# A change to a kernel

A Trainium2 kernel in raw Bass. Each change is traced through the code before it is run; then its result is given, and at the end why.

## The inputs

From the reference program:

~~~python
kernel_name = 'mk_decoder_preln_d1_seqx_r4_682b52'
~~~

The reference program's inputs, by name, type and shape:

~~~text
x: float32 [8, 512, 256]
ctx_1024: float32 [8, 64, 256]
mask_BxSxS2_if1: int32 [8, 512, 64]
L0_attn_w_qkv: float32 [768, 256]
L0_attn_w_out: float32 [256, 256]
L0_xattn_Wq: float32 [256, 256]
L0_xattn_bq: float32 [256]
L0_xattn_Wk: float32 [256, 256]
L0_xattn_bk: float32 [256]
L0_xattn_Wv: float32 [256, 256]
L0_xattn_bv: float32 [256]
L0_xattn_Wo: float32 [256, 256]
L0_xattn_bo: float32 [256]
L0_ffn_Wqkv: float32 [768, 256]
L0_ffn_bqkv: float32 [768]
L0_ffn_Wo: float32 [256, 256]
L0_ffn_bo: float32 [256]
L0_ffn_g1: float32 [256]
L0_ffn_be1: float32 [256]
L0_ffn_g2: float32 [256]
L0_ffn_be2: float32 [256]
L0_ffn_Wg: float32 [8, 256]
L0_ffn_W1: float32 [8, 256, 1024]
L0_ffn_b1: float32 [8, 1024]
L0_ffn_W2: float32 [8, 1024, 256]
L0_ffn_b2: float32 [8, 256]
~~~

## The kernel

This version passes the check below. Parts that the changes do not touch are left out, as marked.

~~~python
from contextlib import ExitStack
from itertools import islice
import concourse.bass as bass
from concourse import mybir
F32 = mybir.dt.float32
BF16 = mybir.dt.bfloat16
I32 = mybir.dt.int32
U32 = mybir.dt.uint32
ALU = mybir.AluOpType
ACT = mybir.ActivationFunctionType
AX = mybir.AxisListType
P = 128
B, S, D = 8, 512, 256
KD = D // P
TILES = S // P
HEADS, HD = 16, 16
WINDOW, PREFIX = 128, 16
CTX = 64
PAIRS = HEADS // 2
PARTS = 6
SPLIT_ROWS = PARTS * HD
SHIFT_ROWS = SPLIT_ROWS + 2
STACKS = ((0, 0, 3), (3, 1, 2), (5, 2, 1))
EPS = 1e-5
QK_SCALE = HD ** -0.5
GROUP = 4
GROUPS = HEADS // GROUP
HEAD_COLS = 3 * 256 + 128
# ... lines 29 to 34 stand in the diff
        self.per, self.ahead = per, ahead
    def count(self, n, k):
        return n * self.per + (k + self.ahead)
    def next(self, n, k):
        return self.count(n, self.per + k)
def group_heads(g):
    return range(GROUP * g, GROUP * g + GROUP)
def wait_apart(eng, passed, sem, value):
    eng.wait_ge(sem, value)
    eng.sem_inc(passed.sem, 1)
def layernorm_statistics(nc, dve, x, stats, moments, passed, sig_stats, sig_moments, n):
    for c in range(TILES):
        nc.vector.bn_stats(stats[:, c, :], x[:, c, :]).then_inc(sig_stats.sem, 1)
    wait_apart(dve, passed, sig_stats.sem, sig_stats.count(n, TILES))
    for c in range(TILES):
        nc.vector.bn_aggr(moments[:, c, :], stats[:, c, :]).then_inc(sig_moments.sem, 1)
def layernorm_rstd(nc, pool, moments, veps, eps, half, rstd, sig_moments, sig_veps, sig_rstd, n):
    pool.wait_ge(sig_moments.sem, sig_moments.count(n, TILES))
    nc.gpsimd.tensor_tensor(veps[:, :], moments[:, :, 1], eps, ALU.add).then_inc(sig_veps.sem, 1)
    pool.wait_ge(sig_veps.sem, sig_veps.count(n, 1))
    nc.gpsimd.tensor_tensor(rstd[:, :], veps[:, :], half, ALU.pow).then_inc(sig_rstd.sem, 1)
# ... lines 56 to 66 left out
CROSS_MAX, WINDOW_MAX = 2 * TILES, 30
EARLY_MAX = 4
EARLY_BEFORE_S2 = min(EARLY_MAX, 1)
SCORE_MAX = CROSS_MAX + WINDOW_MAX
# ... lines 71 to 73 left out
WINDOW_ORDER = [(c, j) for half in range(2) for c in range(TILES) for j in range(8) if j // (2 if c == 0 else 4) == half]
HALF_FILLS = len(WINDOW_ORDER) // 2
WINDOW_ORDER[-2:-2] = [(2, 8), (3, 8)]
PROJECTIONS = ("q0", "k0", "q1", "k1")
def attention_program(nc, t, mem, later_loads):
    ctx = ExitStack()
    with ctx:
        def sb(name, shape, dt=F32):
            return ctx.enter_context(nc.sbuf_tensor(name, shape, dt))
        def signal(name, per, ahead=0):
            return Signal(ctx, nc, name, per, ahead)
        def cross_signal(name, per, ahead=0):
            return Signal(ctx, nc, name, per, ahead - per)
# ... lines 87 to 93 stand in the diff
        w_qkv = sb("w_qkv", [P, KD, 3 * D])
        w_out = sb("w_out", [P, KD, D])
        w_q2 = sb("w_q2", [P, KD, D])
        w_k2 = sb("w_k2", [P, KD, D])
# ... lines 98 to 104 left out
        half = sb("half", [P, TILES])
# ... lines 106 to 117 left out
        xT = sb("xT", [P, KD, S])
        parts = sb("parts", [P, 3, 4, S], BF16)
        rest = sb("rest", [P, 4, S])
        q_rows = sb("q_rows", [SHIFT_ROWS, HEADS, S], BF16)
        k_rows = sb("k_rows", [SHIFT_ROWS, HEADS, S], BF16)
        v_ones = sb("v_ones", [P, TILES, HEADS, 32])
        v_prefix = sb("v_prefix", [P, HEADS, 32])
        top = sb("top", [P, TILES, HEADS])
        top_prefix = sb("top_prefix", [P, 2, HEADS])
        top2 = sb("top2", [P, TILES, HEADS])
        shift = sb("shift", [P, TILES, P], BF16)
        shiftT = sb("shiftT", [P, S], BF16)
        shift2, shiftT2 = shift, shiftT
        probs = sb("probs", [P, 2, GROUP_COLS])
        rden = sb("rden", [P, S])
        sums = sb("sums", [P, 2, S])
        rsum = sb("rsum", [P, 2, TILES, GROUP, 1])
        heads_out = sb("heads_out", [P, TILES, D])
        xn2 = heads_out
        oT = sb("oT", [P, KD, S])
        oT2 = sb("oT2", [P, KD, S])
# ... lines 139 to 146 left out
        k2_rows = sb("k2_rows", [SHIFT_ROWS, HEADS, CTX], BF16)
# ... lines 148 to 152 left out
        ps_max = mem["ps_a"]
# ... lines 154 to 158 left out
        consts_set = signal("consts_set", 0)
# ... lines 160 to 185 left out
        max_full = signal("max_full", SCORE_MAX, EARLY_MAX - CROSS_MAX)
        max_free = signal("max_free", SCORE_MAX, 2 + EARLY_MAX - CROSS_MAX)
# ... lines 188 to 190 left out
        shiftT_ready = signal("shiftT_ready", 1)
        shift_stacked = signal("shift_stacked", 32)
        shift2_hi = cross_signal("shift2_hi", 1)
        shift2_ready = cross_signal("shift2_ready", 1)
# ... lines 195 to 200 stand in the diff
        heads_ready = signal("heads_ready", GROUPS)
        oT_ready = cross_signal("oT_ready", KD)
        out2_recip = cross_signal("out2_recip", KD)
        oT2_ready = cross_signal("oT2_ready", KD)
# ... lines 205 to 225 left out
        passed = signal("waits_passed_vector", 0)
        pool_passed = signal("waits_passed_pool", 0)
# ... lines 228 to 240 left out
        def early_max(n, f):
            lacking = CROSS_MAX if isinstance(n, int) and n == -1 else 0
            return SCORE_MAX - EARLY_MAX + f + lacking
        def window_max(n, f):
            late = f - EARLY_MAX
            if isinstance(n, int) and n == 0:
                return CROSS_MAX + late
            return late
        def cross_max(n, f):
            return (0 if isinstance(n, int) and n == B else WINDOW_MAX) - EARLY_MAX + f
        def exp_window(n, g):
            first = isinstance(n, int) and n == 0
            return 9 * g + (CROSS_EXP if first or g >= GROUPS // 2 else 0)
# ... lines 254 to 285 left out
        with nc.Block() as block:
            @block.sync
            def _(sp):
                n_const = 0
                def const(dst, src):
                    nonlocal n_const
                    sp.dma_start(dst, src).then_inc(consts_loaded.sem, 16)
                    n_const += 1
                def load_x(m):
                    sp.dma_start(x_in[:, :, :], t["x"][m].rearrange("(c p) d -> p c d", p=P)).then_inc(x_loaded.sem, 16)
                load_x(0)
                sp.dma_start(identf[:, :], t["c_identity"]).then_inc(first_loaded.sem, 16)
                for k in range(KD):
# ... lines 299 to 305 stand in the diff
                const(ctx_rows[:, :], t["c_ctx_rows"])
                for dst, src in ((w_out, "w_outT"), (w_q2, "w_q2T"), (w_k2, "w_k2T"), (w_v2, "w_v2T"), (w_o2, "w_o2T")):
                    const(dst[:, :, :], t[src].rearrange("(k p) n -> p k n", p=P))
                const(b_q2[:, :], t["b_q2"])
                const(b_k2[:, :], t["b_k2"])
                const(b_v2[:, :], t["b_v2"].partition_broadcast(P))
                const(b_o2[:, :], t["b_o2"].partition_broadcast(P))
                assert n_const == N_CONST
                def store_part(dst, src, stored):
                    sp.dma_start(dst.rearrange("r h s -> h r s"), src).then_inc(stored.sem, 16)
                def stack_rows(dst, src, repeat, loaded):
# ... lines 317 to 323 left out
                def store_front(n, tile):
                    heads = slice(8 * tile, 8 * tile + 8)
# ... lines 326 to 330 left out
                def stack_front(n, tile):
                    heads = slice(8 * tile, 8 * tile + 8)
                    if not (isinstance(n, int) and n == -1):
                        wait_apart(sp, sp_passed, exp_full.sem, exp_full.count(n, exp_window(n, GROUPS // KD * (tile + 1) - 1) + 9))
# ... lines 335 to 337 left out
                def split_context_queries(n):
                    for tile in range(KD):
                        heads = slice(8 * tile, 8 * tile + 8)
# ... lines 341 to 343 left out
                    for tile in range(KD):
                        heads = slice(8 * tile, 8 * tile + 8)
                        sp.wait_ge(q2_stored[tile].sem, q2_stored[tile].count(n, 16 * 3))
                        stack_rows(q2_rows[:, heads, :], t["ctx_q_parts"][:, :, heads, :], True, q2_loaded[tile])
                def stack_shift2(n):
                    sp.wait_ge(shiftT2_ready.sem, shiftT2_ready.count(n, 1))
                    for part in range(2):
                        sp.dma_start(q2_rows[SPLIT_ROWS + part:SPLIT_ROWS + part + 1, :, :],
                                     shiftT2[part * HEADS:(part + 1) * HEADS, :]).then_inc(shift2_stacked.sem, 16)
                def split_context_keys(n):
# ... lines 354 to 357 left out
                    wait_apart(sp, sp_passed, exp_full.sem, exp_full.count(n, exp_window(n, GROUPS // 2)))
# ... lines 359 to 362 left out
                def iteration(n, last):
# ... lines 364 to 366 left out
                    for rep in range(2):
                        sp.dma_start(ctx_in[rep * CTX:(rep + 1) * CTX, :], t["ctx"][n]).then_inc(ctx_loaded.sem, 16)
# ... lines 369 to 376 left out
                    sp.dma_start(mask_in[:, :, :], tiles_of(t["mask"][n])).then_inc(mask_loaded.sem, 16)
# ... lines 378 to 380 left out
                    for part in range(2):
                        sp.dma_start(q_rows[SPLIT_ROWS + part:SPLIT_ROWS + part + 1, :, :],
                                     shiftT[part * HEADS:(part + 1) * HEADS, :]).then_inc(shift_stacked.sem, 16)
# ... lines 384 to 401 left out
                for dst, src in later_loads:
                    sp.dma_start(dst, src).then_inc(later_loaded.sem, 16)
# ... lines 404 to 412 left out
            def _(pool):
                nc.gpsimd.memset(half[:, :], -0.5).then_inc(consts_set.sem, 1)
                nc.gpsimd.memset(eps[:, :], EPS).then_inc(consts_set.sem, 1)
                def low_parts(n, tiles):
                    for j in tiles:
                        pool.wait_ge(part_mid.sem, part_mid.next(n, j + 1))
                        nc.gpsimd.tensor_tensor(parts[:, 2, j, :], rest[:, j, :], parts[:, 1, j, :],
# ... lines 420 to 425 stand in the diff
                        pool.wait_ge(ln2_done.sem, ln2_done.count(n, TILES))
                        nc.gpsimd.tensor_tensor(x1[:, :, :], x1[:, :, :],
                                                b_o2[:, :].unsqueeze(1).broadcast_to([P, TILES, D]),
                                                ALU.add).then_inc(x1b_ready.sem, 1)
                        for tile in range(KD):
# ... lines 431 to 454 stand in the diff
                low_parts(-1, range(4))
                iteration(0, cross=False)
                with pool.Fori(1, B - 1) as n:
                    iteration(n)
                iteration(B - 1, last=True)
                iteration(B, window=False)
            @block.vector
            def _(dve):
                def ln_first(m):
                    dve.wait_ge(x_loaded.sem, x_loaded.count(m, 16))
                    layernorm_statistics(nc, dve, x_in, stats, moments, passed, ln_stats, ln_moments, m)
                    layernorm_apply(nc, dve, x_in, xn, moments, rstd, ln_rstd, ln_done, m)
                def split_rest(n, tiles):
                    for j in tiles:
# ... lines 469 to 471 left out
                                                       ALU.mult, ALU.subtract).then_inc(part_rest.sem, 1)
                def prefix_values(n):
                    ps = work_take(dve, n, "vg")
# ... lines 475 to 505 stand in the diff
                    dve.wait_ge(hi.sem, hi.count(n, 1))
                    nc.vector.scalar_tensor_tensor(out[:, :, HEADS:2 * HEADS], tops[:, :, :], -1.0,
                                                   out[:, :, 0:HEADS], ALU.mult, ALU.subtract
                                                   ).then_inc(ready.sem, 1)
                def normalise_heads(n, g):
# ... lines 511 to 514 left out
                    cols = slice(GROUP * HD * g, GROUP * HD * (g + 1))
# ... lines 516 to 524 left out
                def residual(n, names, base, out, sig):
                    for i, name in enumerate(names):
                        ps = work_take(dve, n, name)
                        nc.vector.tensor_tensor(out[:, 2 * i:2 * i + 2, :], ps.rearrange("p (c d) -> p c d", c=2),
                                                base[:, 2 * i:2 * i + 2, :], ALU.add).then_inc(sig.sem, 1)
                def context_query_rest(n, tile):
                    ps = work_take(dve, n, f"q2_{tile}")
                    dve.wait_ge(q2_hi.sem, q2_hi.count(n, tile + 1))
                    nc.vector.scalar_tensor_tensor(q2_rest[:, tile, :], ps, b_q2s[:, tile:tile + 1], q2_parts[:, 0, tile, :],
                                                   ALU.add, ALU.subtract).then_inc(q2_left.sem, 1)
                def context_key_rest(n):
                    ps = work_take(dve, n, "k2")
                    dve.wait_ge(k2_hi.sem, k2_hi.count(n, KD))
                    for tile in range(KD):
                        nc.vector.scalar_tensor_tensor(k2_rest[:, tile, :], ps[:, tile * CTX:(tile + 1) * CTX],
                                                       b_k2[:, tile:tile + 1], k2_parts[:, 0, tile, :],
                                                       ALU.add, ALU.subtract).then_inc(k2_left.sem, 1)
                def context_values(n):
                    ps = work_take(dve, n, "v2")
                    nc.vector.tensor_tensor(v2[:, :], ps[:, 0:D], b_v2[:, :], ALU.add).then_inc(v2_biased.sem, 1)
                    dve.wait_ge(v2_biased.sem, v2_biased.count(n, 1))
                    nc.vector.tensor_tensor(v2pair[:, :], v2[:, :], ctx_rows[:, :], ALU.mult).then_inc(v2_ready.sem, 1)
                def iteration(n, window=True, cross=True, last=False):
# ... lines 548 to 575 left out
                    if window:
# ... lines 577 to 581 left out
                        dve.wait_ge(max_free.sem, max_free.count(n, window_max(n, WINDOW_MAX)))
# ... lines 583 to 615 left out
                dve.sem_inc(max_free.sem, 2)
# ... lines 617 to 619 left out
                dve.wait_ge(consts_set.sem, 7)
# ... lines 621 to 627 left out
            def _(act):
                def copy_out(n, name, sig, pieces):
                    ps = work_take(act, n, name)
                    for out, src in pieces(ps):
                        nc.scalar.activation(out, src, ACT.Copy).then_inc(sig.sem, 1)
                def features(n, k):
                    copy_out(n, f"xT{k}", xT_ready, lambda ps: [(xT[:, k, :], ps)])
                def high_part(n, j):
                    ps = work_take(act, n, PROJECTIONS[j])
                    nc.scalar.activation(parts[:, 0, j, :], ps, ACT.Copy,
                                         scale=QK_SCALE if j % 2 == 0 else 1.0).then_inc(part_hi.sem, 1)
# ... lines 639 to 641 left out
                def shift_rows(n, name, out, sig):
                    ps = work_take(act, n, name)
                    nc.scalar.activation(out[:, :], ps.bitcast(BF16)[:, 0:S], ACT.Copy).then_inc(sig.sem, 1)
                def exps(n, user, fills):
                    for f, (lo, width) in fills:
                        act.wait_ge(exp_full.sem, exp_full.count(n, f + 1))
                        nc.scalar.activation(probs[:, user % 2, lo:lo + width], ps_exp[:, f % 2, 0:width],
                                             ACT.Exp).then_inc(exp_done.sem, 1)
# ... lines 650 to 666 left out
                def iteration(n, window=True, cross=True, last=False):
# ... lines 668 to 673 left out
                    if cross:
                        for k in range(KD):
                            copy_out(n, f"xT2_{k}", xT2_ready, lambda ps: [(xT2[:, k, :], ps)])
                        for tile in range(KD):
                            ps = work_take(act, n, f"q2_{tile}")
                            nc.scalar.activation(q2_parts[:, 0, tile, :], ps, ACT.Identity,
                                                 bias=b_q2s[:, tile:tile + 1]).then_inc(q2_hi.sem, 1)
# ... lines 681 to 687 left out
                    for j in range(GROUP + 1):
# ... lines 689 to 693 left out
                        if j == 3 and window:
                            ps = work_take(act, n, "k2")
                            for tile in range(KD):
                                nc.scalar.activation(k2_parts[:, 0, tile, :], ps[:, tile * CTX:(tile + 1) * CTX], ACT.Identity,
                                                     bias=b_k2[:, tile:tile + 1]).then_inc(k2_hi.sem, 1)
# ... lines 699 to 727 left out
                    if window:
                        for g in (2, 3):
                            probs_claim(n, user_window(n, g))
                            for j in range(GROUP + 1):
                                head_exps(n, g, j)
                                if (g, j) == (2, 0) and front:
                                    high_part(n, 3)
                                if (g, j) == (3, 0) and front:
                                    middle_part(n, 3)
                            if g == 3:
# ... lines 738 to 743 stand in the diff
                    for side in range(2):
                        high_part(-1, 2 * tile + side)
                    for side in range(2):
                        middle_part(-1, 2 * tile + side)
                act.wait_ge(consts_set.sem, 7)
                iteration(0, cross=False)
                act.wait_ge(consts_set.sem, 9)
                with act.Fori(1, B - 1) as n:
                    iteration(n)
                iteration(B - 1, last=True)
                iteration(B, window=False)
            @block.tensor
            def _(pe):
# ... lines 757 to 771 left out
                def values(n, i):
                    ps = work_claim(pe, n, f"v{i}")
                    for c in (2 * i, 2 * i + 1):
                        for k in range(KD):
                            mm = nc.tensor.matmul(ps[:, (c % 2) * D:(c % 2 + 1) * D], xT[:, k, c * P:(c + 1) * P],
                                                  w_qkv[:, k, 2 * D:3 * D], start=(k == 0 and c % 2 == 0),
                                                  stop=(k == KD - 1), skip_group_check=True)
                    mm.then_inc(work_full.sem, 1)
                def prefix_values(n):
                    ps = work_claim(pe, n, "vg")
                    for r in range(GROUP):
                        for k in range(KD):
                            mm = nc.tensor.matmul(ps[32 * r:32 * r + 32, 0:D], xT[:, k, 0:32], w_qkv[:, k, 2 * D:3 * D],
                                                  start=(k == 0), stop=(k == KD - 1), skip_group_check=True)
                    mm.then_inc(work_full.sem, 1)
                def max_claim(n, f):
                    pe.wait_ge(max_free.sem, max_free.count(n, f - 1))
# ... lines 789 to 798 stand in the diff
                        pe.wait_ge(loaded.sem, count(n, 16 * 2 * len(STACKS)))
# ... lines 800 to 812 stand in the diff
                            mm = nc.tensor.matmul(ps[:, h * PREFIX:(h + 1) * PREFIX], q_rows[0:SPLIT_ROWS, h, q0:q0 + P],
                                                  k_rows[0:SPLIT_ROWS, h, 0:PREFIX], start=(h == 0), stop=True,
                                                  skip_group_check=True)
                    mm.then_inc(max_full.sem, 1)
                def shift_transposes(n, name, src, ready):
                    ps = work_claim(pe, n, name)
                    pe.wait_ge(ready.sem, ready.count(n, 1))
                    for c in range(TILES):
                        mm = nc.tensor.transpose(ps.bitcast(BF16)[:, c * P:(c + 1) * P], src[:, c, :], ident[:, :])
                    mm.then_inc(work_full.sem, 1)
                def exp_claim(n, f):
                    pe.wait_ge(exp_done.sem, exp_done.count(n, f - 1))
                    return ps_exp[:, f % 2, :]
                def window_shifted(n, g, j):
# ... lines 827 to 839 stand in the diff
                    ps = exp_claim(n, f)
                    nc.tensor.matmul(ps[:, 0:256], ident[:, :], mask_prefix[:, :], start=True, stop=False,
                                     skip_group_check=True)
                    for j, h in enumerate(group_heads(g)):
                        mm = nc.tensor.matmul(ps[32 * j:32 * j + 32, 0:256], k_rows[:, h, 0:32], q_rows[:, h, 256:512],
                                              start=False, stop=True, skip_group_check=True)
                    mm.then_inc(exp_full.sem, 1)
                def window_values(n, g, kt):
                    if kt == 0:
                        if isinstance(n, int) and n == 0:
                            if g >= 2:
                                pe.wait_ge(sums_ready.sem, sums_ready.count(n, g - 1))
                        elif g >= 2:
                            pe.wait_ge(oT2_ready.sem, oT2_ready.count(n, KD))
# ... lines 854 to 859 stand in the diff
                    pr = probs[:, g % 2, :]
                    for j, h in enumerate(group_heads(g)):
                        if kt < TILES:
                            q0, q1 = kt * P, min(kt + 2, TILES) * P
                            lhsT = v_ones[:, kt, h, :]
                            rhs = pr[:, HEAD_COLS * j + 256 * kt:HEAD_COLS * j + 256 * kt + q1 - q0]
                        else:
                            q0, q1 = 256, 512
                            lhsT = v_prefix[:, h, :]
                            rhs = pr[:, GROUP * HEAD_COLS:GROUP * HEAD_COLS + 256]
                        mm = nc.tensor.matmul(ps_out[32 * j:32 * j + 32, g % 2, q0:q1], lhsT, rhs,
# ... lines 871 to 903 left out
                def source_keys(n):
                    ps = work_claim(pe, n, "k2")
                    pe.wait_ge(ctxT_ready.sem, ctxT_ready.count(n, 1))
                    for tile in range(KD):
                        for k in range(KD):
                            mm = nc.tensor.matmul(ps[:, tile * CTX:(tile + 1) * CTX], w_k2[:, k, tile * P:(tile + 1) * P],
                                                  ctxT[:, k, 0, :], start=(tile == 0 and k == 0), stop=(k == KD - 1),
                                                  skip_group_check=True)
# ... lines 912 to 932 left out
                def context_scores(n, tile, query_tiles):
# ... lines 934 to 936 left out
                    for c in query_tiles:
# ... lines 938 to 944 left out
                        for j in range(8):
                            mm = nc.tensor.matmul(ps[:, j * CTX:(j + 1) * CTX], q2_rows[0:SPLIT_ROWS, 8 * tile + j, c * P:(c + 1) * P],
                                                  k2_rows[0:SPLIT_ROWS, 8 * tile + j, :], start=False, stop=True,
                                                  skip_group_check=True)
                        mm.then_inc(max_full.sem, 1)
# ... lines 950 to 960 left out
                def context_values(n, tile, side):
                    if side == 0:
# ... lines 963 to 969 left out
                        pe.wait_ge(exp_done.sem, exp_done.count(n, exp_cross(n, 4 * tile + 3) + 1))
# ... lines 971 to 1101 left out
ROW = 2 * D + 4
NO_TOKEN = float(1 << 20)
E, DF = 8, 1024
KF = DF // P
MH, MD = 4, 64
# ... lines 1107 to 1132 left out
    for name, (shape, dt, src) in shapes.items():
# ... lines 1134 to 1143 left out
def mixing_program(nc, t, mem, consts, keep):
    ctx = ExitStack()
    with ctx:
        def sb(name, shape, dt=F32):
            return ctx.enter_context(nc.sbuf_tensor(name, shape, dt))
        def signal(name, per, ahead=0):
            return Signal(ctx, nc, name, per, ahead)
# ... lines 1151 to 1157 left out
        half = sb("m_half", [P, TILES])
# ... lines 1159 to 1174 left out
        top = sb("m_top", [P, TILES, MH])
        shift = sb("m_shift", [P, TILES, P], BF16)
        shiftT = sb("m_shiftT", [P, S], BF16)
        probs = sb("m_probs", [P, 2, MH * P])
# ... lines 1179 to 1181 left out
        rows = sb("m_rows", [P, TILES, ROW])
        yT = oT
        best = sb("m_best", [P, TILES])
# ... lines 1185 to 1188 left out
        place = sb("m_place", [P, TILES, E])
# ... lines 1190 to 1208 left out
        ps_max, ps_exp, ps_out, ps_work = mem["ps_a"], mem["ps_b"], mem["ps_c"], mem["ps_d"]
        consts_set = signal("m_consts_set", 0)
# ... lines 1211 to 1229 left out
        max_full = signal("m_max_full", TILES)
        max_free = signal("m_max_free", TILES, 2)
# ... lines 1232 to 1235 left out
        exp_done = signal("m_exp_done", TILES, 2)
# ... lines 1237 to 1258 left out
        passed = signal("m_waits_passed_vector", 0)
        pool_passed = signal("m_waits_passed_pool", 0)
# ... lines 1261 to 1287 left out
        with nc.Block() as block:
            @block.sync
            def _(sp):
# ... lines 1291 to 1315 left out
                sp.wait_ge(consts_set.sem, 9)
# ... lines 1317 to 1329 left out
            def _(pool):
                nc.gpsimd.memset(half[:, :], -0.5).then_inc(consts_set.sem, 1)
                nc.gpsimd.memset(eps[:, :], EPS).then_inc(consts_set.sem, 1)
                nc.gpsimd.memset(shift[:, :, :], 0.0).then_inc(consts_set.sem, 1)
                nc.gpsimd.memset(ones16[:, :], 1.0).then_inc(consts_set.sem, 1)
                nc.gpsimd.memset(ones64[:, :], 1.0).then_inc(consts_set.sem, 1)
                nc.gpsimd.memset(kT[:, :, :], 0.0).then_inc(consts_set.sem, 1)
                nc.gpsimd.memset(rows[:, :, 2 * D:ROW], 0.0).then_inc(consts_set.sem, 1)
                nc.gpsimd.memset(filler[:, :], 0.0).then_inc(consts_set.sem, 1)
                pool.wait_ge(consts_set.sem, 8)
                nc.gpsimd.memset(filler[:, 2 * D:2 * D + 1], NO_TOKEN).then_inc(consts_set.sem, 1)
                nc.gpsimd.tensor_scalar(b_qs[:, :], b_q[:, :], M_SCALE, None, ALU.mult).then_inc(consts_set.sem, 1)
                nc.gpsimd.tensor_copy(token[:, :], token0[:, :]).then_inc(token_next.sem, 1)
                pool.wait_ge(consts_set.sem, 10)
# ... lines 1344 to 1346 left out
                def bias(n):
                    pool.wait_ge(ln_done.sem, ln_done.count(n, TILES))
                    nc.gpsimd.tensor_tensor(xnb[:, :, :], xn[:, :, :], b_o[:, :].unsqueeze(1).broadcast_to([P, TILES, D]),
                                            ALU.add).then_inc(xnb_ready.sem, 1)
                def iteration(n, work=True, route=True, last=False):
                    if route:
                        wait_apart(pool, pool_passed, rows_sent.sem, rows_sent.count(n, 0))
                        wait_apart(pool, pool_passed, token_next.sem, token_next.count(n, 0))
                        nc.gpsimd.tensor_copy(rows[:, :, 2 * D], token[:, :]).then_inc(token_written.sem, 1)
                        wait_apart(pool, pool_passed, token_written.sem, token_written.count(n, 1))
                        nc.gpsimd.tensor_scalar(token[:, :], token[:, :], float(TILES * POS), None,
                                                ALU.add).then_inc(token_next.sem, 1)
# ... lines 1359 to 1365 left out
                    if route:
                        wait_apart(pool, pool_passed, rows_loaded.sem, rows_loaded.count(n, 0))
                        wait_apart(pool, pool_passed, y_ready.sem, y_ready.count(n, TILES))
                        wait_apart(pool, pool_passed, slot_ready.sem, slot_ready.count(n, 1))
                        for c in range(TILES):
                            nc.gpsimd.indirect_dma_start(
                                out=t["sorted"], out_offset=bass.IndirectOffsetOnAxis(ap=slot[:, c:c + 1], axis=0),
                                in_=rows[:, c, :], in_offset=None).then_inc(rows_sent.sem, 16)
# ... lines 1374 to 1381 left out
            def _(dve):
# ... lines 1383 to 1389 left out
                def values(n):
                    for i in range(2):
                        ps = work_take(dve, n, f"v{i}")
                        nc.vector.tensor_tensor(v[:, 2 * i:2 * i + 2, :], ps.rearrange("p (c d) -> p c d", c=2),
                                                b_v[:, :].unsqueeze(1).broadcast_to([P, 2, D]),
                                                ALU.add).then_inc(v_ready.sem, 1)
# ... lines 1396 to 1531 left out
            def _(act):
                def iteration(n, work=True, route=True):
                    if work:
# ... lines 1535 to 1537 left out
                        for tile in range(KD):
                            ps = work_take(act, n, f"q{tile}")
                            nc.scalar.activation(qT[:, tile, :], ps, ACT.Identity, scale=M_SCALE,
                                                 bias=b_qs[:, tile:tile + 1]).then_inc(q_ready.sem, 1)
                        for tile in range(KD):
                            ps = work_take(act, n, f"k{tile}")
                            for odd in range(2):
                                own = slice(MD * odd, MD * odd + MD)
                                nc.scalar.activation(kT[own, 2 * tile + odd, :], ps[own, :], ACT.Identity,
                                                     bias=b_k[own, tile:tile + 1]).then_inc(k_ready.sem, 1)
# ... lines 1548 to 1565 left out
            def _(pe):
# ... lines 1567 to 1591 left out
                def add(out, lhsT, rhs):
                    return nc.tensor.matmul(out, lhsT, rhs, start=False, stop=True, skip_group_check=True)
                def scores(n):
                    pe.wait_ge(q_ready.sem, q_ready.count(n, KD))
                    pe.wait_ge(k_ready.sem, k_ready.count(n, MH))
                    for c in range(TILES):
                        pe.wait_ge(max_free.sem, max_free.count(n, c - 1))
                        ps = ps_max[:, c % 2, :]
                        nc.tensor.matmul(ps.rearrange("p (h k) -> p h k", h=MH), ident[:, :], wide, start=True, stop=False,
                                         skip_group_check=True)
# ... lines 1602 to 1610 left out
                def shifted(n, c):
                    pe.wait_ge(exp_done.sem, exp_done.count(n, c - 1))
                    ps = ps_exp[:, c % 2, :]
                    nc.tensor.matmul(ps.rearrange("p (h k) -> p h k", h=MH), ident[:, :], wide, start=True, stop=False,
                                     skip_group_check=True)
# ... lines 1616 to 1660 left out
                def ranks(n):
# ... lines 1662 to 1665 left out
                    for c in range(TILES - 1):
                        later = TILES - 1 - c
# ... lines 1668 to 1713 left out
def expert_program(nc, t, mem, identf, keep):
    ctx = ExitStack()
    with ctx:
        def sb(name, shape, dt=F32):
            return ctx.enter_context(nc.sbuf_tensor(name, shape, dt))
        def signal(name, per, ahead=0):
            return Signal(ctx, nc, name, per, ahead)
# ... lines 1721 to 1723 left out
        half = sb("e_half", [P, 1])
        eps = sb("e_eps", [P, 1])
        row = sb("e_row", [P, UNROLL, ROW])
# ... lines 1727 to 1743 left out
        consts_set = signal("e_consts_set", 0)
# ... lines 1745 to 1762 left out
        passed = signal("e_waits_passed_vector", 0)
        pool_passed = signal("e_waits_passed_pool", 0)
# ... lines 1765 to 1921 left out
def decoder_block(nc, t):
# ... lines 1923 to 1928 left out
    with ExitStack() as ctx:
        mem = {name: ctx.enter_context(nc.psum_tensor(name, [P, 2, 512], F32)) for name in ("ps_a", "ps_b", "ps_c", "ps_d")}
# ... lines 1931 to 1938 left out
def constants():
# ... lines 1940 to 1942 left out
    own = np.where(i[None, :] <= i[:, None], 0, NEG)
# ... lines 1944 to 2004 left out
~~~

## The check

Each version is built for the chip and then run in the instruction-level simulator with its race detector on. The run must end, and the outputs must be finite and agree with the reference within bounds. A version can fail by a data race, a semaphore race, a deadlock, NaN or inf, wrong values, a read of memory that it has not written, or a refusal by the build. The simulator fills memory that was never written with NaN and refuses most reads of bytes that still belong to an earlier tile.

## Change 1, to the kernel above

~~~diff
--- before.py
+++ after.py
@@ -29,6 +29,7 @@
 GROUP_COLS = GROUP * HEAD_COLS + 256
 NEG = -(2.0 ** 30)
 NEG_MASK = -(2.0 ** 100)
+LEAST = -(2.0 ** 127)
 class Signal:
     def __init__(self, ctx, nc, name, per, ahead=0):
         self.sem = ctx.enter_context(nc.semaphore(name))
@@ -87,7 +88,7 @@
         identf = sb("identf", [P, P])
         ident = sb("ident", [P, P], BF16)
         mask_qk = sb("mask_qk", [P, 2, 256], BF16)
-        mask_kq = sb("mask_kq", [P, 640], BF16)
+        mask_first = sb("mask_first", [P, P], BF16)
         mask_prefix = sb("mask_prefix", [P, 256], BF16)
         prefix_rows = sb("prefix_rows", [P, HEADS])
         ctx_rows = sb("ctx_rows", [P, D])
@@ -195,6 +196,7 @@
         shiftT2_ready = cross_signal("shiftT2_ready", 1)
         exp_full = signal("exp_full", CROSS_EXP + WINDOW_EXP, -CROSS_EXP)
         exp_done = signal("exp_done", CROSS_EXP + WINDOW_EXP, 2 - CROSS_EXP)
+        probs_cut = signal("probs_cut", 2 * HEADS)
         probs_used = signal("probs_used", CROSS_SUMS + WINDOW_SUMS, 2 - CROSS_SUMS)
         sums_ready = signal("sums_ready", GROUPS)
         sums_recip = signal("sums_recip", GROUPS)
@@ -299,7 +301,7 @@
                     sp.dma_start(w_qkv[:, k, :], t["w_qkvT"][k * P:(k + 1) * P, :]).then_inc(first_loaded.sem, 16)
                 const(ident[:, :], t["c_identity16"])
                 const(mask_qk[:, :, :], t["c_mask_qk"])
-                const(mask_kq[:, :], t["c_mask_kq"])
+                const(mask_first[:, :], t["c_mask_kq"][:, P:2 * P])
                 const(mask_prefix[:, :], t["c_mask_prefix"])
                 const(prefix_rows[:, :], t["c_prefix_rows"])
                 const(v_prefix[:, :, :], t["c_prefix_ones"])
@@ -420,6 +422,19 @@
                                                 ALU.subtract).then_inc(part_lo.sem, 1)
                 def ln_first(m):
                     layernorm_rstd(nc, pool, moments, veps, eps[:, :], half[:, :], rstd, ln_moments, ln_veps, ln_rstd, m)
+                keep_zero = pool.to_reg(0.0)
+                def cut(n, g, j):
+                    f = exp_window(n, g) + 2 * j
+                    wait_apart(pool, pool_passed, exp_done.sem, exp_done.count(n, f + 2))
+                    own = probs[:, g % 2, HEAD_COLS * j:HEAD_COLS * j + 1024].rearrange("p (t w) -> p t w", w=256)[:, :, 0:P]
+                    nc.gpsimd.affine_select(own, own, [[0, TILES], [1, P]], ALU.is_ge, keep_zero, base=0,
+                                            channel_multiplier=-1).then_inc(probs_cut.sem, 1)
+                    later = probs[:, g % 2, HEAD_COLS * j + 256:HEAD_COLS * j + 768].rearrange("p (t w) -> p t w", w=256)[:, :, P:2 * P]
+                    nc.gpsimd.affine_select(later, later, [[0, 2], [-1, P]], ALU.is_gt, keep_zero, base=0,
+                                            channel_multiplier=1).then_inc(probs_cut.sem, 1)
+                def cut_group(n, g, heads=range(GROUP)):
+                    for j in heads:
+                        cut(n, g, j)
                 def iteration(n, window=True, cross=True, last=False):
                     if cross:
                         layernorm_rstd(nc, pool, moments2, veps2, eps[:, :], half[:, :], rstd2, ln2_moments, ln2_veps, ln2_rstd, n)
@@ -431,24 +446,28 @@
                             pool.wait_ge(q2_mid.sem, q2_mid.count(n, tile + 1))
                             nc.gpsimd.tensor_tensor(q2_parts[:, 2, tile, :], q2_rest[:, tile, :], q2_parts[:, 1, tile, :],
                                                     ALU.subtract).then_inc(q2_lo.sem, 1)
+                    if window:
+                        cut_group(n, 0)
                     if window and not last:
                         ln_first(n + 1)
                     if window:
+                        cut_group(n, 1)
                         pool.wait_ge(k2_mid.sem, k2_mid.count(n, 1))
                         nc.gpsimd.tensor_tensor(k2_parts[:, 2, :, :], k2_rest[:, :, :], k2_parts[:, 1, :, :],
                                                 ALU.subtract).then_inc(k2_lo.sem, 1)
-                    if window and not last:
-                        low_parts(n, range(4))
+                    if window:
+                        if not last:
+                            low_parts(n, range(3))
+                        cut_group(n, 2)
+                        cut_group(n, 3, range(1))
+                        if not last:
+                            low_parts(n, (3,))
+                        cut_group(n, 3, range(1, GROUP))
                 pool.wait_ge(consts_set.sem, 2)
                 ln_first(0)
                 nc.gpsimd.memset(v_ones[:, :, :, HD:HD + 1], 1.0).then_inc(consts_set.sem, 1)
                 nc.gpsimd.memset(v_ones[:, :, :, HD + 1:32], 0.0).then_inc(consts_set.sem, 1)
                 nc.gpsimd.memset(shift[:, :, :], 0.0).then_inc(consts_set.sem, 1)
-                pool.wait_ge(consts_set.sem, 5)
-                nc.gpsimd.memset(k_rows[SPLIT_ROWS:SHIFT_ROWS, :, :], 1.0).then_inc(consts_set.sem, 1)
-                pool.wait_ge(consts_set.sem, 6)
-                nc.gpsimd.memset(k2_rows[SPLIT_ROWS:SHIFT_ROWS, :, :], 1.0).then_inc(consts_set.sem, 1)
-                pool.wait_ge(consts_set.sem, 7)
                 pool.wait_ge(consts_loaded.sem, 16 * N_CONST)
                 nc.gpsimd.tensor_scalar(b_q2s[:, :], b_q2[:, :], QK_SCALE, None, ALU.mult).then_inc(consts_set.sem, 1)
                 nc.gpsimd.tensor_scalar(w_q2[:, :, :], w_q2[:, :, :], QK_SCALE, None, ALU.mult).then_inc(consts_set.sem, 1)
@@ -475,31 +494,39 @@
                     nc.vector.tensor_tensor(v_prefix[:, :, 0:HD], ps[:, 0:D].rearrange("p (h w) -> p h w", w=HD),
                                             prefix_rows[:, :].unsqueeze(2).broadcast_to([P, HEADS, HD]),
                                             ALU.mult).then_inc(vprefix_ready.sem, 1)
-                def maximum(n, place, out_of, f):
-                    dve.wait_ge(max_full.sem, max_full.count(n, place + 1))
-                    out, src = out_of(f, ps_max[:, place % 2, :])
-                    nc.vector.tensor_reduce(out, src, AX.X, ALU.max).then_inc(max_free.sem, 1)
+                def window_maximum(n, place, f):
+                    c, j = WINDOW_ORDER[f]
+                    ps = ps_max[:, place % 2, :]
+                    if j == 8:
+                        dve.wait_ge(max_full.sem, max_full.count(n, place + 1))
+                        nc.vector.tensor_reduce(top_prefix[:, c - 2, :],
+                                                ps[:, 0:HEADS * PREFIX].rearrange("p (h k) -> p h k", h=HEADS),
+                                                AX.X, ALU.max).then_inc(max_free.sem, 1)
+                        return
+                    wait_apart(dve, passed, max_full.sem, max_full.count(n, place + 1))
+                    heads, width = (4, P) if c == 0 else (2, 2 * P)
+                    mask = mask_qk[:, 1, P:2 * P] if c == 0 else mask_qk[:, min(c, 2) - 1, :]
+                    for i in range(heads):
+                        h = heads * j + i
+                        scores = ps[:, i * width:(i + 1) * width]
+                        best = nc.vector.tensor_tensor_reduce(scores, scores, mask, 1.0, LEAST, ALU.add, ALU.max, top[:, c, h:h + 1])
+                    best.then_inc(max_free.sem, 1)
                 def early_maxima(n, fills):
                     for f in fills:
-                        maximum(n, early_max(n, f), window_fill, f)
+                        window_maximum(n, early_max(n, f), f)
                 def window_maxima(n, fills):
                     for f in fills:
                         if f >= EARLY_MAX:
-                            maximum(n, window_max(n, f), window_fill, f)
+                            window_maximum(n, window_max(n, f), f)
                 def context_maxima(n):
                     for f in range(CROSS_MAX):
-                        maximum(n, cross_max(n, f), context_fill, f)
+                        c, tile, place = f % TILES, f // TILES, cross_max(n, f)
+                        dve.wait_ge(max_full.sem, max_full.count(n, place + 1))
+                        nc.vector.tensor_reduce(top2[:, c, 8 * tile:8 * tile + 8],
+                                                ps_max[:, place % 2, :].rearrange("p (h k) -> p h k", h=8),
+                                                AX.X, ALU.max).then_inc(max_free.sem, 1)
                     dve.wait_ge(max_free.sem, max_free.count(n, cross_max(n, CROSS_MAX)))
                     shift_parts(n, top2, shift2, shift2_hi, shift2_ready)
-                def window_fill(f, ps):
-                    c, j = WINDOW_ORDER[f]
-                    if j == 8:
-                        return top_prefix[:, c - 2, :], ps[:, 0:HEADS * PREFIX].rearrange("p (h k) -> p h k", h=HEADS)
-                    heads = 4 if c == 0 else 2
-                    return top[:, c, heads * j:heads * (j + 1)], ps.rearrange("p (h k) -> p h k", h=heads)
-                def context_fill(f, ps):
-                    c, tile = f % TILES, f // TILES
-                    return top2[:, c, 8 * tile:8 * tile + 8], ps.rearrange("p (h k) -> p h k", h=8)
                 def shift_parts(n, tops, out, hi, ready):
                     nc.vector.tensor_scalar(out[:, :, 0:HEADS], tops[:, :, :], -1.0, None,
                                             ALU.mult).then_inc(hi.sem, 1)
@@ -738,6 +765,11 @@
                                 group_sums(n, 2)
                         group_sums(n, 3)
                 act.sem_inc(exp_done.sem, 2)
+                act.wait_ge(consts_set.sem, 2)
+                for rows, width in ((k_rows, S), (k2_rows, CTX)):
+                    zeros = half[SPLIT_ROWS:SHIFT_ROWS, 0:1].unsqueeze(2).broadcast_to([SHIFT_ROWS - SPLIT_ROWS, HEADS, width])
+                    nc.scalar.activation(rows[SPLIT_ROWS:SHIFT_ROWS, :, :], zeros, ACT.Identity, scale=0.0, bias=1.0
+                                         ).then_inc(consts_set.sem, 1)
                 for k in range(KD):
                     features(-1, k)
                 for tile in range(KD):
@@ -789,10 +821,7 @@
                     return ps_max[:, f % 2, :]
                 def window_scores(n, f, early=False):
                     c, j = WINDOW_ORDER[f]
-                    if c == 0:
-                        heads, width, mask = 4, P, mask_qk[:, 1, P:2 * P]
-                    else:
-                        heads, width, mask = 2, 2 * P, mask_qk[:, min(c, 2) - 1, :]
+                    heads, width = (4, P) if c == 0 else (2, 2 * P)
                     if f % HALF_FILLS == 0 and f < 2 * HALF_FILLS:
                         loaded = rows_loaded[f // HALF_FILLS]
                         count = loaded.next if early else loaded.count
@@ -800,13 +829,10 @@
                     q0 = c * P
                     ps = max_claim(n, early_max(n, f) if early else window_max(n, f))
                     if j < 8:
-                        nc.tensor.matmul(ps.rearrange("p (h k) -> p h k", h=heads), ident[:, :],
-                                         mask.unsqueeze(1).broadcast_to([P, heads, width]),
-                                         start=True, stop=False, skip_group_check=True)
                         for i in range(heads):
                             h = heads * j + i
                             mm = nc.tensor.matmul(ps[:, i * width:(i + 1) * width], q_rows[0:SPLIT_ROWS, h, q0:q0 + P],
-                                                  k_rows[0:SPLIT_ROWS, h, q0 + P - width:q0 + P], start=False,
+                                                  k_rows[0:SPLIT_ROWS, h, q0 + P - width:q0 + P], start=(i == 0),
                                                   stop=True, skip_group_check=True)
                     else:
                         for h in range(HEADS):
@@ -827,13 +853,15 @@
                     f = exp_window(n, g) + 2 * j
                     if j < GROUP:
                         h = group_heads(g)[j]
-                        for tiles, mask in (((0, 1), mask_kq[:, 0:512]), ((2, 3), mask_kq[:, 256:640])):
+                        for tiles in ((0, 1), (2, 3)):
                             ps = exp_claim(n, f)
-                            nc.tensor.matmul(ps[:, 0:mask.shape[-1]], ident[:, :], mask, start=True, stop=False, skip_group_check=True)
+                            if tiles[0] == 0:
+                                nc.tensor.matmul(ps[:, P:2 * P], ident[:, :], mask_first[:, :], start=True, stop=False,
+                                                 skip_group_check=True)
                             for i, kt in enumerate(tiles):
                                 q0, q1 = kt * P, min(kt + 2, TILES) * P
                                 mm = nc.tensor.matmul(ps[:, 256 * i:256 * i + q1 - q0], k_rows[:, h, kt * P:(kt + 1) * P],
-                                                      q_rows[:, h, q0:q1], start=False, stop=True, skip_group_check=True)
+                                                      q_rows[:, h, q0:q1], start=(kt == 2), stop=True, skip_group_check=True)
                             mm.then_inc(exp_full.sem, 1)
                             f += 1
                         return
@@ -854,6 +882,7 @@
                         else:
                             pe.wait_ge(sums_ready.sem, sums_ready.count(n, 0))
                         pe.wait_ge(exp_done.sem, exp_done.count(n, exp_window(n, g) + 9))
+                        pe.wait_ge(probs_cut.sem, probs_cut.count(n, 2 * GROUP * (g + 1)))
                         if g == 0:
                             pe.wait_ge(v_ready.sem, v_ready.count(n, 2))
                             pe.wait_ge(vprefix_ready.sem, vprefix_ready.count(n, 1))
~~~

### Trace

1. Hunks in order.
- `LEAST` is a new constant.
- `mask_kq` [P,640] becomes `mask_first` [P,128], loaded from columns 128 to 255.
- Semaphore `probs_cut`, 32 per iteration, is new.
- GpSimd gains `cut`, two `affine_select` per head on `probs`. Its order in `iteration` changes.
- GpSimd loses the memsets of `k_rows` and `k2_rows` rows 96 and 97, and the waits on `consts_set` for 5, 6 and 7.
- VectorE fuses mask and maximum, writing `ps_max` in place and `top`.
- ScalarE gains two writes of the rows 96 and 97, each raising `consts_set`.
- TensorE drops mask matmuls in `window_scores` and those for tiles (2,3) in `window_shifted`, and gains a wait on `probs_cut`.

2. Does `window_scores` still start its bank properly? Each j < 8 fill writes 4×128 or 2×256 columns, all 512 of one bank. The first matmul has `start=(i == 0)`, which clears the written-bits of the whole bank. The others, with `start=False`, land on clear bits and overwrite. Closed by the zero-region rule on the Trainium skill's PSUM page. The j == 8 branch already had `start=(h == 0)`.

3. `window_shifted`, tiles (0,1): the mask matmul with `start=True` writes columns 128 to 255 and clears the bank. kt=0 writes 0 to 255: overwrite below 128, add above. kt=1 writes 256 to 511, overwriting. Tiles (2,3): kt=2 starts at 0 to 255, and kt=3 writes 256 to 383 on clear bits. No stale sum remains.

4. Does `cut` touch the right columns? `HEAD_COLS` is 896 and `GROUP_COLS` is 3840. For j=3, `own` spans 2688 to 3711 before slicing, inside the slot. Its four blocks start at 0, 256, 512 and 768 of the head, the own-tile blocks of kt 0 to 3. The condition w − p ≥ 0 keeps queries at or after the key. `later` takes head columns 384 to 511 and 640 to 767, the next-tile halves of kt 1 and 2, keeping p − w > 0, which is distance below 128 = `WINDOW`. kt=0's next-tile half keeps its additive mask, and kt=3 has no next tile. The operands are SBUF, as GpSimd needs.

5. Are the counts right? `exp_done` starts with 2 from `act.sem_inc`, and its `ahead` is 2 − CROSS_EXP. At n=0, g=0, j=0, f is CROSS_EXP, so the wait is for 4, meaning both fills of the head have finished. At j=3 it is 10, eight fills. At n=1, g=0 the CROSS_EXP term is absent from f and the base is one full period, which starts after the previous period's fills. `probs_cut` rises 2×16=32 per iteration; TensorE waits n·32 + 8(g+1), so 8 for n=0, g=0 and 32 for g=3. They agree.

6. Can a slot be rewritten by ScalarE while GpSimd cuts it? TensorE reads only after `probs_cut`, and ScalarE claims the slot through `probs_claim`; its body is left out. The printed order gives exp, cut, values.

7. Does the GpSimd order deadlock? `cut(n,3,0)` needs the exps of (3,0); `low_parts(n,(3,))` needs `middle_part(n,3)`, which ScalarE issues after `head_exps(n,3,0)`. Consistent. `ln_first(n+1)` now stands after `cut_group(n,0)`; VectorE's matching lines are left out, so nothing is concluded there.

8. VectorE's `tensor_tensor_reduce`: one input is PSUM (`scores`), the other SBUF (`mask`), within the one-PSUM-input limit. Output is fp32 in place, and `top[:, c, h:h+1]` gets the maximum. Only the last raises `max_free`. The queue is strict FIFO, and the bank is handed back after the last instruction; finishing of the earlier ones rests on the pipeline flush between VectorE operations. Unmasked future scores are exponentiated against a shift from allowed keys only; a modest excess stays finite and the select drops it.

9. Now the constants. Who writes rows 96 and 97? ScalarE, from `half[SPLIT_ROWS:SHIFT_ROWS, 0:1]` after `act.wait_ge(consts_set.sem, 2)`. The first two increments are `half` and `eps`; GpSimd itself waits for 2 before anything later, so this wait is exact. The value is −0.5·0 + 1 = 1, and start partition 96 is a quadrant start.

10. What does `consts_set` count? Before: `half`, `eps` (2), two `v_ones` and `shift` (5), `k_rows` (6), `k2_rows` (7), then `pool.wait_ge(consts_set.sem, 7)`, then `b_q2s` and `w_q2` (9). Level 7 meant exactly the first seven. After: GpSimd gives 5, ScalarE gives 2 in its own time, and GpSimd gives 2 more. The total is still 9, so no hang.

11. Does anything hold `b_q2s` back until ScalarE's two? The wait that did it is removed. What remains is `pool.wait_ge(consts_loaded.sem, 16 * N_CONST)`. The SP `const` calls shown do not wait on ScalarE. `ln_first(0)` waits on VectorE's moments, and that chain waits on `x_loaded`. None passes through ScalarE.

12. So `dve.wait_ge(consts_set.sem, 7)` can be met by 2+3+2 from ScalarE, or by 2+3+2 from GpSimd's scalings with ScalarE at zero, or by a mix. In the second case VectorE goes on with rows 96 and 97 not known written. ScalarE's own `act.wait_ge(consts_set.sem, 7)` has the same weakness: 5 from GpSimd's early memsets is no longer implied by a bare total without its own increments counted. `wait_ge(…, 9)` needs all nine and is safe.

13. Would timing hide it? ScalarE needs only `half`, while the scalings wait for all constants, so the ordinary run probably reaches 7 the intended way. The ambiguity is in the order, though, not the values: two engines raise one semaphore with no edge between ScalarE's increments and GpSimd's last two, while a wait stands in the middle.

14. Weighing: masks, counts, PSUM bits and `probs` order hold up on the printed lines. The fault met first is level 7 of `consts_set`, which different increments can reach once the GpSimd wait for 7 is gone. It appears in the setup, before iteration 0 on VectorE. A data race on rows 96 and 97 would be its consequence and is less certain, since later ScalarE signals may order it. Forecast: a semaphore race.

Verdict before the run: it fails with a semaphore race (chance of passing: 30 in 100).

### Result

The version passed the check. It also gave the right result on a Trainium2 chip.

## Why change 1 passed

A near version failed with a data race:

~~~text
RaceCondition: Single-core race (core 0)
WRITE(masked) without proper synchronization with prior op WRITE(masked) which is DVE instruction #17, but this WRITE is only synchronized with DVE instructions through #14.
Prior Instruction I-803 : DVE TENSOR_TENSOR_REDUCE_ADD_MAX out=[dt.bfloat16@masked_set:[[512, 128], [1, 128]], dt.float32@top_set:[[64, 128], [1, 1]]] in=[dt.float32@ps_a_set:[[1024, 128], [1, 128]], dt.bfloat16@mask_qk_set+384:[[512, 128], [1, 128]], -170141183460469230000000000000000000000, 1] isa_opcode=174 verify=True op_name=TENSOR_TENSOR_REDUCE_ADD_MAX rd1_en=True subdim=0 shape=CustomDveShape.TTSS imm2=0.0 row=1 perf_max=0 stateful=False 
[cut]
~~~

From that version to this one:

~~~diff
--- before.py
+++ after.py
@@ -125,5 +125,4 @@
         v_prefix = sb("v_prefix", [P, HEADS, 32])
         top = sb("top", [P, TILES, HEADS])
-        masked = sb("masked", [P, 2, 256], BF16)
         top_prefix = sb("top_prefix", [P, 2, HEADS])
         top2 = sb("top2", [P, TILES, HEADS])
@@ -510,6 +509,6 @@
                     for i in range(heads):
                         h = heads * j + i
-                        best = nc.vector.tensor_tensor_reduce(masked[:, i % 2, 0:width], ps[:, i * width:(i + 1) * width],
-                                                              mask, 1.0, LEAST, ALU.add, ALU.max, top[:, c, h:h + 1])
+                        scores = ps[:, i * width:(i + 1) * width]
+                        best = nc.vector.tensor_tensor_reduce(scores, scores, mask, 1.0, LEAST, ALU.add, ALU.max, top[:, c, h:h + 1])
                     best.then_inc(max_free.sem, 1)
                 def early_maxima(n, fills):
~~~

The easiest place to break was the new `tensor_tensor_reduce` in `window_maximum`. Besides the maximum it must write a full elementwise result, and nothing waits between the heads of one fill.

Here that result goes back over its own input: `scores = ps[:, i * width:(i + 1) * width]`. The slices of a fill are disjoint (4×128 or 2×256), and so are the `top` columns. A bank is written again only after `best.then_inc(max_free.sem, 1)`, TensorE's claim and `max_full`. The fp32 output also keeps PSUM writes 4 bytes wide.

The near version wrote `masked[:, i % 2, 0:width]`. The message names #17, writing `masked` from its start and reading `ps_a` from its start with a width-128 mask, so head i=0 of a c=0 fill. The clashing write is likely i=2 of that fill, which takes the same half; the message does not print it. Synchronization reached only #14.

The deciding rule comes from the message: two VectorE writes of the same bytes need a wait or an explicit drain between them. The Trainium skill's VectorE page reports stale same-engine reads without one, and calls the flush a start-to-start gap, not a visibility fence; it does not measure this write pair.

The trace in hindsight. Steps 12 to 14 went wrong: "can be met by 2+3+2 from ScalarE, or by 2+3+2 from GpSimd's scalings". Of nine increments ScalarE gives only two, so any seven include GpSimd's first five, the last of them the `shift` memset. Step 12's claim that those five are "no longer implied" is false.

Rows 96 and 97 are read by TensorE, not by the printed VectorE code. ScalarE writes them before `features(-1, k)`, and the projections need `xT`; with ScalarE's strict FIFO queue, the `xT_ready` signals follow those writes. Step 14 left this as "may order it". The checker accepted the wait for 7; no message says why.

Step 8 relied on "the pipeline flush" instead of checking whether successive outputs share bytes. Disjoint slices are what hold there, with `max_free` on the last instruction of each fill in a strict FIFO queue.

To carry over. When a fused VectorE reduce gains an elementwise output, check whether successive instructions write the same bytes with no wait between them. When several engines raise one counter, work out which increments the waiter already knows from its earlier waits, whether more than one set of the others can reach the level, and what the waiter actually uses.
